# A change to a kernel

A Trainium2 kernel in raw Bass. Each change is traced through the code before it is run; then its result is given, and at the end why.

## The inputs

From the reference program:

~~~python
kernel_name = 'mk_sandwich_d1_jaxref_r8_afa092'
_drawn_inputs = setup_inputs
def setup_inputs(seed: int=0):
    np.random.seed(seed)
    _w = jnp.asarray
    def _L0_attn_setup():
        import jax, jax.numpy as jnp
        import numpy as np
        B, S, E, H = (4, 512, 128, 16)
        D = E // H
        def _phi(x):
            return jax.nn.elu(x) + 1.0
        key = jax.random.key(seed)
        k1, k2, k3 = jax.random.split(key, 3)
        x = jax.random.normal(k1, (B, S, E), dtype=jnp.float32)
        W_qkv = jax.random.normal(k2, (E, 3 * E), dtype=jnp.float32) * E ** (-0.5)
        b_qkv = jnp.zeros((3 * E,), dtype=jnp.float32)
        W_proj = jax.random.normal(k3, (E, E), dtype=jnp.float32) * E ** (-0.5)
        b_proj = jnp.zeros((E,), dtype=jnp.float32)
        return {'x': x, 'W_qkv': W_qkv, 'b_qkv': b_qkv, 'W_proj': W_proj, 'b_proj': b_proj}
    _L0_attn_in = _L0_attn_setup()
    def _L0_ffn_setup():
        import jax, jax.numpy as jnp
        import numpy as np
        EPS = 1e-05
        LN_EPS = 1e-05
        NUM_EXPERTS = 8
        TOP_K = 2
        HIDDEN = 128
        INTER = 256
        def _swiglu(x, wg, wu, wd):
            return jax.nn.silu(x @ wg) * (x @ wu) @ wd
        key = jax.random.key(seed)
        ks = jax.random.split(key, 10)
        B, S, H, I, E = (8, 512, HIDDEN, INTER, NUM_EXPERTS)
        std_h = 1.0 / np.sqrt(H)
        std_i = 1.0 / np.sqrt(I)
        return {'x': jax.random.normal(ks[0], (B, S, H), dtype=jnp.float32), 'ln_scale': jnp.ones((H,), dtype=jnp.float32), 'ln_bias': jnp.zeros((H,), dtype=jnp.float32), 'gate_w': jax.random.normal(ks[1], (E, H), dtype=jnp.float32) * 0.01, 'Wg': jax.random.normal(ks[2], (E, H, I), dtype=jnp.float32) * std_h, 'Wu': jax.random.normal(ks[3], (E, H, I), dtype=jnp.float32) * std_h, 'Wd': jax.random.normal(ks[4], (E, I, H), dtype=jnp.float32) * std_i, 'sWg': jax.random.normal(ks[5], (H, I), dtype=jnp.float32) * std_h, 'sWu': jax.random.normal(ks[6], (H, I), dtype=jnp.float32) * std_h, 'sWd': jax.random.normal(ks[7], (I, H), dtype=jnp.float32) * std_i}
    _L0_ffn_in = _L0_ffn_setup()
    _d = {'L0_attn_x': _L0_attn_in['x'], 'L0_attn_W_qkv': _L0_attn_in['W_qkv'], 'L0_attn_b_qkv': _L0_attn_in['b_qkv'], 'L0_attn_W_proj': _L0_attn_in['W_proj'], 'L0_attn_b_proj': _L0_attn_in['b_proj'], 'L0_ffn_ln_scale': _L0_ffn_in['ln_scale'], 'L0_ffn_ln_bias': _L0_ffn_in['ln_bias'], 'L0_ffn_gate_w': _L0_ffn_in['gate_w'], 'L0_ffn_Wg': _L0_ffn_in['Wg'], 'L0_ffn_Wu': _L0_ffn_in['Wu'], 'L0_ffn_Wd': _L0_ffn_in['Wd'], 'L0_ffn_sWg': _L0_ffn_in['sWg'], 'L0_ffn_sWu': _L0_ffn_in['sWu'], 'L0_ffn_sWd': _L0_ffn_in['sWd']}
    _x0 = _d['L0_attn_x']
    _d['L0_attn_x'] = jax.random.normal(jax.random.fold_in(jax.random.key(seed), 1), (8, 1024, 128), dtype=_x0.dtype)
    del _x0
    return _d
def setup_inputs(seed=0):
    import zlib
    import numpy as np
    out = dict(_drawn_inputs(seed))
    spreads = {'L0_attn_b_qkv': (0.0, 0.1),
     'L0_attn_b_proj': (0.0, 0.1),
     'L0_ffn_ln_scale': (1.0, 0.2),
     'L0_ffn_ln_bias': (0.0, 0.1)}
    factors = {}
    for name, (base, spread) in spreads.items():
        noise = np.random.default_rng([zlib.crc32(name.encode()), seed]).standard_normal(out[name].shape)
        drawn = base * np.exp(spread * noise) if base else spread * noise
        out[name] = jnp.asarray(drawn.astype(out[name].dtype))
    for name, factor in factors.items():
        out[name] = (out[name] * factor).astype(out[name].dtype)
    return out
~~~

## The kernel

This version passes the check below. Parts that the changes do not touch are left out, as marked.

~~~python
import concourse.bass as bass
from concourse import mybir
from contextlib import ExitStack
import itertools
import math
P = 128
E = 128
B, S = 8, 1024
NT = S // P
HEADS, D = 16, 8
INTER = 256
IC = INTER // P
NE = 8
TOK = B * S
W = 2 * P
CAP = TOK + W
ROW = E + 16
UNITS = 2 * TOK // W + NE
SLOTS = NE * CAP + NE * W
PADS = 2 * (NE * W + NE * W)
TILES = 2
WSLOTS = 4
XDEEP = 4
SLOTS_C = 4
LANES = 4
C_ADD_AT = (9, 14)
C_HELD_ADD_AT = (5, 11)
C_SCALE_ADD_AT = (3, 8)
C_GROUPS = ((0, 1, 8), (1, 2, 8), (3, 2, 8), (5, 2, 6), (7, 1, 4))
C_HELD = 3
QU = 8
GROUPS = UNITS // QU
HALF = QU // 2
HALVES = UNITS // HALF
YB = 4
STORED_FIRST = 2
FIRST = 5
WINDOW = 2
N1 = 32
N2 = UNITS - N1
J1 = N1 // QU
SEG = 3 * NE
FIRST_DONE = 48
SECOND_DONE = 64
LN_EPS = 1e-5
EPS = 1e-5
SHIFT = 17
WARM = 24
PHI_NEXT_AT = (20, 23)
PHI_1_AT = (5, 9, 13, 16, 20)
THIRD = 0.375
X_STATS_AT = (16, 17, 18, 19, 21, 22, 24, 25)
PHI_AT = (15, 17, 20, 23, 25, 26, 29)
WEIGHTS_AT = (17, 19, 22, 23, 24, 25, 27)
ROUTER_AT = tuple(range(43, 59))
PRODUCTS_AT = (40, 47, 58, 66)
SLOTS_AT = (59, 60, 61, 62)
RANK_AT = 4
FIRST_XNORM = 4
STAGES = 7
LATE = 2
STRAND = 6
SPLIT_STEP = 41
SEVENTH = B - 2
RANKS_OF = {5: SEVENTH, 21: B - 1}
T_AT = (14, 16)
LOGITS_AT = 18
COUNT_AT = 24
X_AHEAD = 3
SLOTS7_FROM = 5
MAIN_FROM = 5
ROUTER_FROM = 18
WEIGHTS_FROM = 21
SLOTS_FROM = 22
TABLE_FROM = 24
U_AFTER = 12
UT_AFTER = (14, 16)
EXP_AFTER = {4: SEVENTH, 20: B - 1}
SCATTER_AFTER = (4, 20)
MID = 8
PADS_AFTER = 27
TABLE1_AT = tuple(range(1, 36, 2))
C_LOAD_AT = (51, 53, 55, 57, 59)
C_FROM = 53
C_STRAND = 3
C_NORM_FROM = {0: 62, 1: 67}
C_NORM_STEP = 2
PACK_AT = 5
XNT_AT = 6
Q_AT = 6
XN_TILES = {1: range(0, 4), 2: range(4, 6), 4: range(6, 8)}
EXP_AT = 5
KEEP = 2 * NT * E + NT
def program(nc, x, w_qkv, b_qkv, w_proj, b_proj, ln_scale, ln_bias, gate_w, wg, wu, wd, swg, swu, swd, out):
    f32, f32r, bf16, i32 = mybir.dt.float32, mybir.dt.float32r, mybir.dt.bfloat16, mybir.dt.int32
    ALU, ACT, AX = mybir.AluOpType, mybir.ActivationFunctionType, mybir.AxisListType
# ... lines 97 to 99 left out
    wgu_dram = nc.dram_tensor("wgu_dram", (NE, P, 2 * INTER), f32, kind="Internal").ap()
    slots_dram = nc.dram_tensor("slots_dram", (SLOTS, ROW), f32, kind="Internal").ap()
    routed_dram = nc.dram_tensor("routed_dram", (2 * TOK + PADS, E), f32, kind="Internal").ap()
    routed_v = routed_dram[0:2 * TOK, :].rearrange("(b p t) f -> b p (t f)", b=B, p=P)
    ctx = ExitStack()
    with ctx:
        def sb(name, shape, dt=f32):
            return ctx.enter_context(nc.sbuf_tensor(name, shape, dt))
        def pb(name):
            return ctx.enter_context(nc.psum_tensor(name, [P, 512], f32))
        def sem(name):
            return ctx.enter_context(nc.semaphore(name))
# ... lines 112 to 284 left out
        def of(b, n, k=0):
            return b * n + k
        def is_int(b):
            return isinstance(b, int)
        def w_unit(i):
            return wgu[0][:, i % WSLOTS, :]
        def pair(b):
            places = [wgu[1][:, i * NE // 2:(i + 1) * NE // 2, :].rearrange("p e n -> p (e n)") for i in range(2)]
            places += [pad_rows[:, :, :].rearrange("p e n -> p (e n)")[:, 0:2 * NT * E], u_rows_[:, :, :, :].rearrange("p a t n -> p (a t n)")[:, 0:2 * NT * E]]
            return places[b % SLOTS_C].rearrange("p (t c n) -> p t c n", c=2, n=E)
        def late(b):
            return is_int(b) and b >= B - LATE
        def uT_at(b):
            return xnT if is_int(b) and b == B - 1 else uT
        def kept(b, a, z):
            return keep[:, ds(b, 1), a:z].rearrange("p b n -> p (b n)")
        def schedule(step):
            for s in range(B):
                step(s, s % 2)
        def u_bank(k, i):
            return bank_t[1 if is_int(k) and k == B - 1 else 1 - i]
        def x_bank(n):
            return bank_t[0 if n < N1 else n % 2]
        def y_bank(n):
            return bank_h[n % 2]
        def has(b):
            return not is_int(b) or 0 <= b < B
        block = ctx.enter_context(nc.Block())
        @block.sync
        def _(sp):
            def load_x(b):
                if b >= 2:
                    sp.wait_ge(x_loaded[b % 2], 16 * (b // 2))
                sp.dma_start(kept(b, 0, NT * E), x_v[b, :, :]).then_inc(x_loaded[b % 2], 16)
# ... lines 319 to 352 left out
            def load_weights(n):
                e = sp.value_load(unit_ei[0:1, n:n + 1], min_val=0, max_val=NE - 1)
                sp.dma_start(w_unit(n), wgu_dram[ds(e, 1), :, :].rearrange("e p n -> p (e n)")).then_inc(w_in[n % WSLOTS], 16)
            def load_unit(n):
                i = n % QU
                row = sp.value_load(unit_row[0:1, n:n + 1], min_val=0, max_val=SLOTS - W)
                sp.dma_start(xb[i // HALF][:, TILES * (i % HALF):TILES * (i % HALF) + TILES, :],
                             slots_dram[ds(row, W), :].rearrange("(p t) n -> p t n", t=TILES)).then_inc(xb_in[i], 16)
            def load_pads():
                sp.wait_ge(pads_ready, 1)
                for e in range(NE):
                    row = sp.value_load(pad_i[0:1, e:e + 1], min_val=0, max_val=NE * CAP - W)
                    sp.dma_start(slots_dram[ds(row, W), :].rearrange("(p t) n -> p (t n)", t=TILES),
                                 pad_rows[:, TILES * e:TILES * e + TILES, :].rearrange("p t n -> p (t n)")).then_inc(pads_in, 16)
            def load_pair(b):
                if b >= SLOTS_C:
                    sp.wait_ge(pair_read, b - SLOTS_C + 1)
                sp.dma_start(pair(b).rearrange("p t c n -> p (t c n)"), routed_v[b, :, :]).then_inc(pair_in[b % SLOTS_C], 16)
            def load_last_pair():
                sp.wait_ge(pair_read, B - SLOTS_C)
                for done, at in ((pair_in[(B - 1) % SLOTS_C], slice(0, NT * E)), (pair_in_2, slice(NT * E, 2 * NT * E))):
                    sp.dma_start(pair(B - 1).rearrange("p t c n -> p (t c n)")[:, at], routed_v[B - 1, :, at]).then_inc(done, 16)
            def store(b):
                sp.wait_ge(res_ready, b + 1)
                sp.dma_start(out_v[b, :, :], kept(b, 0, NT * E)).then_inc(stored, 16)
            def store_last():
                mid = NT // 2 * E
                for i, (a, z) in enumerate(((mid, 2 * mid), (0, mid))):
                    sp.wait_ge(res_ready, B + i)
                    sp.dma_start(out_v[B - 1, :, a:z], kept(B - 1, a, z)).then_inc(stored, 16)
            sp.wait_ge(table_ready, 1)
            sp.wait_ge(w_out, 32)
            for n in range(WSLOTS):
                load_weights(n)
            for lane in lane_out:
                sp.wait_ge(lane, 16 * (2 * NT // LANES) * FIRST)
            sp.wait_ge(xnT_ps, 2 * B)
            for n in range(HALF):
                load_unit(n)
            sp.wait_ge(sum_ps, B)
            for n in range(HALF, QU):
                load_unit(n)
            for n in range(UNITS - WSLOTS):
                sp.wait_ge(up_ps, n + 1)
                if n + WSLOTS == N1:
                    sp.wait_ge(table_ready, 2)
                load_weights(n + WSLOTS)
                if n == PADS_AFTER:
                    load_pads()
                if n % HALF == 0:
                    sp.wait_ge(yi_sb, n // HALF + 1)
                if n + QU < N1 or N1 <= n < UNITS - QU:
                    load_unit(n + QU)
                if n == N1 - 1:
                    sp.wait_ge(pads_in, 16 * NE)
                    for lane in lane_out:
                        sp.wait_ge(lane, 16 * (2 * NT // LANES) * B)
                    for i in range(QU):
                        load_unit(N1 + i)
                if n == C_LOAD_AT[0]:
                    for place in y_out:
                        for done in place:
                            sp.wait_ge(done, 16 * HALF * (FIRST_DONE // HALF // YB))
                if n in C_LOAD_AT:
                    load_pair(C_LOAD_AT.index(n))
            for place in y_out:
                for done in place:
                    sp.wait_ge(done, 16 * HALF * (SECOND_DONE // HALF // YB))
            for b in range(FIRST, B - 1):
                load_pair(b)
            for b in range(STORED_FIRST):
                store(b)
            for place in range(YB):
                for done in y_out[place]:
                    sp.wait_ge(done, 16 * HALF * len(range(place, HALVES, YB)))
            load_last_pair()
            for b in range(STORED_FIRST, B - 1):
                store(b)
            store_last()
            sp.wait_ge(stored, 16 * (B + 1))
        @block.gpsimd
        def _(pool):
            g = nc.gpsimd
            n = [0]
            def link(ins):
                n[0] += 1
                ins.then_inc(setup, 1)
            link(g.memset(ident[:, :], 0.0))
            link(g.memset(ones[:, :], 1.0))
            link(g.memset(ones_bf[:, :], 1.0))
# ... lines 443 to 463 left out
            link(g.iota(tok2[:, :].rearrange("p (b t) -> p b t", b=B), [[2 * S, B], [2, NT]], base=0, channel_multiplier=2 * NT, allow_small_or_imprecise_dtypes=True))
            link(g.iota(unit_no[:, :], [[1, UNITS]], base=0, channel_multiplier=0, allow_small_or_imprecise_dtypes=True))
            pool.wait_ge(setup, n[0])
            link(g.affine_select(out=ident[:, :], in_=ident[:, :], compare_op=ALU.not_equal, fill=1.0, base=0, pattern=[[-1, P]], channel_multiplier=1))
# ... lines 468 to 473 left out
            pool.wait_ge(zero_rows, 2)
            link(g.iota(spare_rows[:, :, E:E + 1], [[2, TILES * NE], [0, 1]], base=2 * TOK + 2 * NE * W, channel_multiplier=2 * TILES * NE, allow_small_or_imprecise_dtypes=True))
            link(g.iota(pad_rows[:, :, E:E + 1], [[2 * P, TILES * NE], [0, 1]], base=2 * TOK, channel_multiplier=2, allow_small_or_imprecise_dtypes=True))
            pool.wait_ge(setup, n[0])
            pool.sem_inc(spares, 1)
            pool.wait_ge(ew_loaded, 16 * (4 + NE))
            def scatter(k, par):
                pool.wait_ge(slots_ready, k + 1)
                for i in range(2 * NT):
                    t, c = divmod(i, 2)
                    at = k * 2 * NT + i
                    if (i % LANES if k < FIRST else i) == 0 and at:
                        for lane in lane_out:
                            pool.wait_ge(lane, 16 * (at // LANES))
                    if k >= FIRST and i >= WINDOW:
                        pool.wait_ge(lane_out[(at - WINDOW) % LANES], 16 * ((at - WINDOW) // LANES + 1))
                    g.indirect_dma_start(slots_dram, bass.IndirectOffsetOnAxis(ap=slot_i[par][:, c * NT + t:c * NT + t + 1], axis=0),
                                         u_row[par][:, t, :], None).then_inc(lane_out[i % LANES], 16)
            def scatter_y(n):
                h, k = n // HALF, n % HALF
                if k == 0:
                    pool.wait_ge(yi_sb, h + 1)
                for t in range(TILES):
                    pool.wait_ge(y_sb, TILES * n + t + 1)
                    at = TILES * k + t
                    g.indirect_dma_start(routed_dram, bass.IndirectOffsetOnAxis(ap=yi[:, h % (2 * YB), at:at + 1], axis=0), yb[h % YB][:, at, :], None).then_inc(y_out[h % YB][t], 16)
            for k in range(SEVENTH):
                scatter(k, k % 2)
            for n in range(SCATTER_AFTER[0]):
                scatter_y(n)
            scatter(SEVENTH, SEVENTH % 2)
            for n in range(*SCATTER_AFTER):
                scatter_y(n)
            scatter(B - 1, (B - 1) % 2)
            for n in range(SCATTER_AFTER[1], UNITS):
                scatter_y(n)
        @block.tensor
        def _(pe):
            mm = nc.tensor.matmul
            pe.wait_ge(consts, 1)
            def gate_sums():
                pe.wait_ge(setup_ps, 1)
                mm(bank_h[0][:, 0:NE], ones[:, :], gate_s[:, :], start=True, stop=True)
                mm(bank_h[0][:, NE:2 * NE], ln_bi_w[:, :], gate_t[:, :], start=True, stop=True).then_inc(setup_ps, 1)
            def attn(k, uses):
                pe.wait_ge(kvm_sb, of(k, 1, 1))
                pe.wait_ge(pq_sb, of(k, 2, 2))
                for i in uses:
                    if i < 2:
                        pe.wait_ge(pk_sb, of(k, 4, 4))
# ... lines 524 to 548 left out
            def queries(f):
                for i in range(2):
                    pe.wait_ge(xnT_sb, of(f, 2, i + 1))
                    if not is_int(f) or f > 0:
                        pe.wait_ge(att_sb, of(f, 4, i - 1))
                    if f == 0:
                        mm(bank_p[i][:, :], wqkv[:, 0:E], xnT[:, i * 512:(i + 1) * 512], start=True, stop=False)
                        pe.wait_ge(bias_set, 1)
                        mm(bank_p[i][:, :], bias_bf[:, 0:E], ones_bf[:, :], start=False, stop=True).then_inc(q_ps, 1)
                    else:
                        mm(bank_p[i][:, :], bias_bf[:, 0:E], ones_bf[:, :], start=True, stop=False)
                        mm(bank_p[i][:, :], wqkv[:, 0:E], xnT[:, i * 512:(i + 1) * 512], start=False, stop=True).then_inc(q_ps, 1)
# ... lines 561 to 577 left out
            def shared(m, par, stage, tiles=range(4)):
                half = 1 if stage in (3, 5, 6) else 0
                H = m * 2 + half
                k = par * 2 + half
                first = is_int(m) and m == 0 and half == 0
                def gate_up(c, which):
                    bank = ring[(k + 2 * c + which) % 4]
                    last = mm(bank[:, :], swgu[:, which * INTER + c * P:which * INTER + (c + 1) * P], uT_at(m)[:, half * 512:(half + 1) * 512], start=True, stop=True)
                    last.then_inc(sup_ps if which else sgate_ps, 1)
                if first and stage == 0:
                    pe.wait_ge(setup_ps, 3)
                if stage in (0, 3):
                    pe.wait_ge(uT_sb, of(m, 2, half + 1))
                    if half:
                        pe.wait_ge(shid_sb, of(m, 4, 1))
# ... lines 593 to 597 left out
                if stage in (2, 5):
                    gate_up(1, 0)
                    if not first:
                        pe.wait_ge(sy_sb, of(m, 2, half))
                    gate_up(1, 1)
                if stage in (4, 6):
                    pe.wait_ge(shid_sb, of(m, 4, 2 * half + 2))
                    for t in tiles:
                        for c in range(IC):
# ... lines 607 to 609 left out
            def transpose_u(k, par, uses):
                for i in uses:
                    pe.wait_ge(u_act if i else u_dve, of(k, 1, 1))
                    if i == 1 and has(k + 1):
                        pe.wait_ge(kvm_sb, of(k, 1, 2))
                    if i == 1 and k == B - 1:
                        pe.wait_ge(uT_sb, 2 * k + 1)
                    for t in range(4 * i, 4 * i + 4):
                        last = nc.tensor.transpose(u_bank(k, i)[:, (t % 4) * P:(t % 4 + 1) * P], u_row[par][:, t, 0:E], ident[:, :])
                    last.then_inc(uT_ps, 1)
            def logits(k):
                for t in range(NT):
                    if t % 4 == 0:
                        pe.wait_ge(uT_sb, of(k, 2, t // 4 + 1))
                    last = mm(bank_t[1][:, t * NE:(t + 1) * NE], uT_at(k)[:, t * P:(t + 1) * P], gate_c[:, :], start=True, stop=True)
                last.then_inc(logit_ps, 1)
            def ranks(m):
                pe.wait_ge(oh_ready, of(m, 1, 1))
                o = bank_t[1]
                if m in (FIRST, B - 1):
                    mm(o[:, 128:128 + NE], ones_bf[:, 0:P], total_bf[:, :], start=True, stop=True)
                oh = oh_bf[:, :, :].rearrange("p t e -> p (t e)")
                mm(o[:, 64:128], tri[:, :], oh, start=True, stop=False)
                for s in range(1, NT):
                    mm(o[:, 64 + s * NE:128], ones_bf[:, 0:P], oh[:, 0:(NT - s) * NE], start=False, stop=False)
                mm(o[:, 64:128], ones_bf[:, 0:P], total_bf[:, :].unsqueeze(1).to_broadcast([P, NT, NE]), start=False, stop=True).then_inc(rank_ps, 1)
# ... lines 636 to 660 left out
            def late_stages(m):
                for stage in range(STAGES):
                    shared(m, m % 2, stage)
            def last_batch(n):
                m = B - 1
                if n in T_AT:
                    transpose_u(m, m % 2, [T_AT.index(n)])
                if n == LOGITS_AT:
                    pe.wait_ge(uT_sb, 2 * B)
                    logits(m)
                if n in RANKS_OF:
                    ranks(RANKS_OF[n])
                if n == COUNT_AT:
                    pe.wait_ge(oh_ready, B + 1)
                    mm(bank_t[1][:, 128:128 + NE], ones_bf[:, 0:P], total_bf[:, :], start=True, stop=True).then_inc(cnt_ps, 1)
# ... lines 676 to 685 left out
            def load_pack(j):
                pe.reg_load(pack_reg, unit_pack[0:1, ds(j, 1)])
            def group_experts():
                at = {i: 3 * (i if i >= 0 else QU + 2 + i) for i in range(-2, QU)}
                number = pe.snap(pack_reg, min_val=0, max_val=(1 << 3 * (QU + 2)) - 1)
                return {i: ((number >> at[i]) & (NE - 1)).with_bounds(min_val=0, max_val=NE - 1) for i in at}
            def transpose_x(x_bank_, i, j):
                k = i % QU
                pe.wait_ge(xb_in[k], (j + i // QU) * 16 + 16)
                for t in range(TILES):
                    last = nc.tensor.transpose(x_bank_[:, t * P:(t + 1) * P], xb[k // HALF][:, TILES * (k % HALF) + t, 0:E], ident[:, :])
                last.then_inc(xbT_ps, 1)
            def gate_up(j, n_, i, first):
                pe.wait_ge(w_in[i % WSLOTS], j * (16 * QU // WSLOTS) + 16 * (i // WSLOTS) + 16)
                for bank, which, done, read in ((bank_g, 0, gate_ps, silu), (bank_p, 1, up_ps, hid_sb)):
                    if not first or i >= 2:
                        pe.wait_ge(read, n_ - 1)
                    for c in range(IC):
                        last = mm(bank[i % 2][:, c * W:(c + 1) * W], w_unit(i)[:, which * INTER + c * P:which * INTER + (c + 1) * P], xbT[:, i % XDEEP, :], start=True, stop=True)
                    last.then_inc(done, 1)
            def down(n_, i, e, first):
                if not first:
                    pe.wait_ge(y_sb, TILES * n_ - TILES)
                bank = bank_h[i % 2]
                for t in range(TILES):
                    for c in range(IC):
                        last = mm(bank[:, t * E:(t + 1) * E], hid[:, i % XDEEP, c * W + t * P:c * W + (t + 1) * P],
                                  wdn[:, ds(e, 1), c * E:(c + 1) * E].rearrange("p e n -> p (e n)"), start=c == 0, stop=c == IC - 1)
                last.then_inc(y_ps, 1)
            def group(j, one, first, final):
                e = group_experts()
                for i in range(QU):
                    n_ = j * QU + i
                    if one:
                        last_batch(n_)
                    if not (final and i >= QU - X_AHEAD):
                        pe.wait_ge(xbT_sb, n_ + 3 if one else n_ + 2)
                        transpose_x(bank_t[0 if one else (i + X_AHEAD) % 2], i + X_AHEAD, j)
                    pe.wait_ge(xbT_sb, n_ + 1)
                    gate_up(j, n_, i, first)
                    if i == PACK_AT and not final:
                        load_pack(j + 1)
                    if not first or i >= 2:
                        down(n_ - 2, (i - 2) % QU, e[i - 2], first and one and i < 4)
                return e
            def drain(j, e):
                for i in (QU - 2, QU - 1):
                    n_ = j * QU + i
                    pe.wait_ge(hid_sb, n_ + 1)
                    down(n_, i, e[i], False)
            load_pack(0)
            pe.wait_ge(sy_sb, 2 * (B - LATE))
            pe.wait_ge(att_sb, 4 * B)
            pe.wait_ge(uT_sb, 2 * (B - 1))
            for n in range(X_AHEAD):
                if n:
                    pe.wait_ge(xbT_sb, n)
                transpose_x(bank_t[0], n, 0)
            for j in range(J1):
                e = group(j, True, j * QU in (0, MID), j == J1 - 1)
                if (j + 1) * QU == MID:
                    drain(j, e)
                    pe.wait_ge(silu, MID)
                    pe.wait_ge(y_sb, TILES * MID)
                    late_stages(B - 2)
                    pe.wait_ge(sy_sb, 2 * (B - 1))
            drain(J1 - 1, e)
            pe.wait_ge(silu, N1)
            pe.wait_ge(y_sb, TILES * N1)
            late_stages(B - 1)
            pe.wait_ge(table_ready, 2)
            load_pack(J1)
            for n in range(X_AHEAD):
                if n >= 2:
                    pe.wait_ge(xbT_sb, N1 + n - 1)
                transpose_x(bank_t[n % 2], n, J1)
            pe.wait_ge(sy_sb, 2 * B)
            group(J1, False, True, False)
            with pe.Fori(J1 + 1, GROUPS - 1) as j:
                group(j, False, False, False)
            e = group(GROUPS - 1, False, False, True)
            drain(GROUPS - 1, e)
        @block.scalar
        def _(act):
            A = nc.scalar.activation
            def xnT_of(f):
                for i in range(2):
                    act.wait_ge(xnT_ps, of(f, 2, i + 1))
                    A(xnT[:, i * 512:(i + 1) * 512], bank_t[i][:, :], ACT.Copy).then_inc(xnT_sb, 1)
            def exps_q(f):
                for i in range(2):
                    act.wait_ge(q_ps, of(f, 2, i + 1))
                    A(q_e[:, i, :], bank_p[i][:, :], ACT.Exp, bias=minus1[:, 0:1]).then_inc(q_exp, 1)
            def exps_kv(f):
                for i in range(4):
                    act.wait_ge(kv_ps, of(f, 4, i + 1))
                    o = bank_p[i % 2][:, :].rearrange("p (h n) -> p h n", h=2)
                    A(v1[:, 2 * i:2 * i + 2, 0:E], o[:, :, E:2 * E], ACT.Copy)
                    A(k_e[:, i % 2, :, :], o[:, :, 0:E], ACT.Exp, bias=minus1[:, 0:1]).then_inc(kv_exp, 1)
            def silu_of(n):
                act.wait_ge(gate_ps, n + 1)
                A(act_g[n % XDEEP], bank_g[n % 2][:, :], ACT.Silu).then_inc(silu, 1)
            def u_of(k, par):
                act.wait_ge(norm_done, of(k, 1, 3))
                for t in range(NT // 2, NT):
                    ins = A(u_row[par][:, t, 0:E], kept(k, t * E, (t + 1) * E), ACT.Identity, bias=nb_r[par][:, t:t + 1], scale=r_r[par][:, NT + t:NT + t + 1])
                ins.then_inc(u_act, 1)
            def xn_of(f, par, tiles):
                act.wait_ge(norm_done, of(f, 1, 1))
                for t in tiles:
                    ins = A(xn[:, t, 0:E], kept(f, t * E, (t + 1) * E), ACT.Identity, bias=nb_r[par][:, NT + t:NT + t + 1], scale=r_r[par][:, 2 * NT + t:2 * NT + t + 1])
                if t == (NT - 1 if f else NT // 2 - 1):
                    ins.then_inc(xn_act, 1)
            def router_exp(m):
                act.wait_ge(r_ready, of(m, 1, 1))
                A(r_exp[:, :, :], r_in[:, :, :], ACT.Exp).then_inc(r_done, 1)
            def uT_of(k, i):
                if i:
                    A(u_row[k % 2][:, :, E], tok2[:, k * NT:(k + 1) * NT], ACT.Copy)
                act.wait_ge(uT_ps, of(k, 2, i + 1))
                A(uT_at(k)[:, i * 512:(i + 1) * 512], u_bank(k, i)[:, :], ACT.Copy).then_inc(uT_sb, 1)
            def step(s, par):
                if has(s):
                    exps_q(s)
                if has(s - 2) and not late(s - 2):
                    shared(s - 2, par, STAGES - 1)
                if has(s):
                    exps_kv(s)
                k = s - 1
                if has(k):
                    u_of(k, 1 - par)
                    uT_of(k, 0)
                own = has(k) and not late(k)
                for stage in range(STAGES):
                    if has(s + 1) and stage == XNT_AT:
# ... lines 821 to 829 left out
            def shared(m, par, stage):
                half = 1 if stage in (3, 5, 6) else 0
                k = par * 2 + half
                if stage in (0, 2, 3, 5):
                    c = 1 if stage in (2, 5) else 0
                    act.wait_ge(sgate_ps, of(m, 4, 2 * half + c + 1))
                    if not (is_int(m) and m == 0 and half == 0):
                        act.wait_ge(shid_sb, of(m, 4, 2 * half + c - 1))
                    A(act_s[:, c, :], ring[(k + 2 * c) % 4][:, :], ACT.Silu).then_inc(ssilu, 1)
                if stage in (4, 6):
                    act.wait_ge(sy_ps, of(m, 2, half + 1))
                    A(kept(m, (NT + 4 * half) * E, (NT + 4 * half + 4) * E), ring[k % 4][:, :], ACT.Copy).then_inc(sy_sb, 1)
            def late_stages(m):
                for stage in range(STAGES):
                    shared(m, m % 2, stage)
            def last_batch(n):
                m = B - 1
                if n == U_AFTER:
                    u_of(m, m % 2)
                if n in UT_AFTER:
                    uT_of(m, UT_AFTER.index(n))
                if n in EXP_AFTER:
                    router_exp(EXP_AFTER[n])
# ... lines 853 to 861 left out
            def x_of(n):
                act.wait_ge(xbT_ps, n + 1)
                A(xbT[:, n % XDEEP, :], x_bank(n)[:, 0:W], ACT.Copy).then_inc(xbT_sb, 1)
            def y_of(n):
                h, k = n // HALF, n % HALF
                act.wait_ge(y_ps, n + 1)
                if k == 0:
                    if h >= YB:
                        for done in y_out[h % YB]:
                            act.wait_ge(done, 16 * HALF * (h // YB))
                    else:
                        act.wait_ge((sum_ps, attn_ps, setup_ps, x1_done)[h], (B, 4 * B, 3, B)[h])
                for t in range(TILES):
                    at = TILES * k + t
                    A(yb[h % YB][:, at, :], y_bank(n)[:, t * E:(t + 1) * E], ACT.Copy, scale=yw[:, h % (2 * YB), at:at + 1]).then_inc(y_sb, 1)
            def c_norm(g):
                first, batches, act_tiles = C_GROUPS[g]
                act.wait_ge(rc_ready, g + 1)
                for h in range(batches):
                    for t in range(act_tiles):
                        y = kept(first + h, (NT + t) * E, (NT + t + 1) * E)
                        at = slice(h * NT + t, h * NT + t + 1)
                        ins = A(y, y, ACT.Identity, bias=shift[:, g % 2, at], scale=r_c[:, g % 2, at])
                        if t == act_tiles - 1:
                            ins.then_inc(y_normed, 1)
                        yield
            def units(a, z):
                for n in range(a, a + X_AHEAD):
                    x_of(n)
                for n in range(a, z):
                    if n == MID:
                        y_of(n - 2)
                        y_of(n - 1)
                        act.wait_ge(hid_sb, MID)
                        late_stages(B - 2)
                        act.wait_ge(shid_sb, 4 * (B - 1))
                    if n + X_AHEAD < z:
                        x_of(n + X_AHEAD)
                    silu_of(n)
                    if n >= a + 2 and n not in (MID, MID + 1):
                        y_of(n - 2)
                    last_batch(n)
                    for g in early_norm:
                        if n >= C_NORM_FROM[g]:
                            for _ in range(C_NORM_STEP):
                                next(early_norm[g], None)
                y_of(z - 2)
                y_of(z - 1)
            early_norm = {g: c_norm(g) for g in C_NORM_FROM}
            act.wait_ge(shid_sb, 4 * (B - LATE))
            act.wait_ge(pq_sb, 2 * B)
            units(0, N1)
            act.wait_ge(hid_sb, N1)
            late_stages(B - 1)
            act.wait_ge(shid_sb, 4 * B)
            units(N1, UNITS)
            for g in range(len(C_GROUPS)):
                for _ in early_norm[g] if g in early_norm else c_norm(g):
                    pass
        @block.vector
        def _(dv):
            v = nc.vector
            base, n = [0], [0]
            def inc(ins):
                n[0] += 1
                ins.then_inc(dve, 1)
                return n[0]
            def wait(k=None):
                dv.wait_ge(dve, base[0] + (n[0] if k is None else k))
            def link(ins):
                inc(ins)
                wait()
# ... lines 934 to 958 left out
            def tile_stats(src, st):
                for t in range(NT):
                    k = inc(v.bn_stats(st(t), src(t)))
                    if t < NT - 1:
                        yield
                return k
# ... lines 965 to 1010 left out
            def phi(f):
                for i in range(2):
                    dv.wait_ge(q_exp, of(f, 2, i + 1))
                    v.scalar_tensor_tensor(out=pqT[:, i * 512:(i + 1) * 512], in0=q_e[:, i, :], scalar=1.0, in1=bank_p[i][:, :],
                                           op0=ALU.min, op1=ALU.max).then_inc(pq_sb, 1)
                    yield
                for i in range(4):
                    dv.wait_ge(kv_exp, of(f, 4, i + 1))
                    v.scalar_tensor_tensor(out=pk[:, 2 * i:2 * i + 2, :], in0=k_e[:, i % 2, :, :], scalar=1.0,
                                           in1=bank_p[i % 2][:, :].rearrange("p (h n) -> p h n", h=2)[:, :, 0:E],
                                           op0=ALU.min, op1=ALU.max).then_inc(pk_sb, 1)
                    yield
                dv.wait_ge(sum_ps, of(f, 1, 1))
# ... lines 1024 to 1027 left out
            def hidden(n):
                dv.wait_ge(silu, n + 1)
                dv.wait_ge(up_ps, n + 1)
                v.tensor_tensor(hid[:, n % XDEEP, :], act_g[n % XDEEP], bank_p[n % 2][:, :], ALU.mult).then_inc(hid_sb, 1)
            def products(m, par):
                for half in range(2):
                    for c in range(2):
                        count = of(m, 4, 2 * half + c + 1)
                        dv.wait_ge(ssilu, count)
                        dv.wait_ge(sup_ps, count)
                        if not (is_int(m) and m == 0):
                            dv.wait_ge(sy_ps, of(m, 2, half - 1))
                        v.tensor_tensor(hid_s[:, half, c, :], act_s[:, c, :], ring[(par * 2 + half + 2 * c + 1) % 4][:, :], ALU.mult).then_inc(shid_sb, 1)
                        yield
            def attention(f):
# ... lines 1043 to 1054 left out
            def residual(k, par):
                x1 = kept(k, 0, NT * E).rearrange("p (t n) -> p t n", n=E)
                for t in range(NT):
                    last = v.scalar_tensor_tensor(out=x1[:, t, :], in0=att[:, t, :], scalar=r_a[:, t:t + 1], in1=kept(k, t * E, (t + 1) * E), op0=ALU.mult, op1=ALU.add)
                    if t < NT - 1:
                        yield
                last.then_inc(x1_done, 1)
                v.scalar_tensor_tensor(out=kept(k, 2 * NT * E, KEEP), in0=mean_a[:, :], scalar=-0.5, in1=r_a[:, :], op0=ALU.mult, op1=ALU.mult)
                yield
                dv.wait_ge(x1_done, of(k, 1, 1))
                dv.sem_inc(dve_passed, 1)
                yield from tile_stats(lambda t: x1[:, t, :], lambda t: st_r[par][:, t, :])
            def x_stats(g, par):
                dv.wait_ge(x_loaded[par], (g - par) * 8 + 16)
                dv.sem_inc(dve_passed, 1)
                yield from tile_stats(lambda t: kept(g, t * E, (t + 1) * E), lambda t: st_r[par][:, NT + t, :])
                yield
# ... lines 1072 to 1103 left out
            def att_norm(f):
                k = yield from tile_stats(lambda t: att[:, t, :], lambda t: st_a[:, t, :])
                yield from moments(st_a[:, :, :], mean_a[:, :], sum_a[:, :], gap_a[:, :], ve_a[:, :], E * LN_EPS, k)
                yield from rsqrt(r_a[:, :], ve_a[:, :], nt_a[:, :])
            def bc(a):
                return a.unsqueeze(2).to_broadcast([P, NT, NE])
            def per_e(a):
                return a.unsqueeze(1).to_broadcast([P, NT, NE])
# ... lines 1112 to 1199 left out
            def main(s, par):
                if has(s - 1):
                    yield from residual(s - 1, 1 - par)
                    yield from norms(s - 1, s + 1 if has(s + 1) else None, 1 - par)
                    yield from u_rows(s - 1, 1 - par)
                if has(s):
                    yield from attention(s)
                    yield from att_norm(s)
            def x_first(g, par):
                yield from x_stats(g, par)
                yield from norms(None, g, par)
                if g == 1:
                    yield from x_stats(g + 1, 1 - par)
            def nothing():
                return iter(())
# ... lines 1215 to 1282 left out
            def table2():
# ... lines 1284 to 1327 left out
                wait(c)
                yield from numbers(N1, UNITS)
            def closing(m, tail):
                yield from slots(m, m % 2)
                for _ in tail:
                    yield
                dv.wait_ge(slots_ready, B)
                v.tensor_copy(total_bf[:, :], total[:, :]).then_inc(oh_ready, 1)
                yield
            def second_last(m):
                yield from slots(m, m % 2)
                yield from weights(m, m % 2)
            def some(strand, count):
                for _ in range(count):
                    next(strand)
                    yield
            phi_1 = phi(1)
            def step(s, par):
                phis = phi_1 if s == 1 else phi(s) if has(s) else nothing()
                side = [(phis, PHI_1_AT if s == 1 else PHI_AT),
                        (x_first(1, 1) if is_int(s) and s == 0 else x_stats(s + 2, par) if has(s + 2) else nothing(), X_STATS_AT),
                        (weights(s - 2, par) if has(s - 2) and not late(s - 2) else nothing(), WEIGHTS_AT),
                        (router(s - 1, 1 - par) if has(s - 1) else nothing(), ROUTER_AT),
                        (slots(s - 1, 1 - par) if has(s - 1) and s <= SEVENTH else nothing(), SLOTS_AT),
                        (products(s - 1, 1 - par) if has(s - 1) and not late(s - 1) else nothing(), PRODUCTS_AT),
                        (table1() if s == FIRST + 2 else nothing(), TABLE1_AT)]
                if is_int(s) and s == 0:
# ... lines 1355 to 1357 left out
                for i, _ in enumerate(main(s, par)):
# ... lines 1359 to 1363 left out
                    yield i
                assert s <= SEVENTH or not any(next(strand, None) for strand, _ in side)
                for strand, _ in side:
                    for _ in strand:
# ... lines 1368 to 1371 left out
            for t in range(NT // 2, NT):
                last = v.tensor_scalar(xn[:, t, 0:E], kept(0, t * E, (t + 1) * E), r_r[0][:, 2 * NT + t:2 * NT + t + 1], nb_r[0][:, NT + t:NT + t + 1], ALU.mult, ALU.add)
            last.then_inc(xn_dve, 1)
            for _ in weights_setup():
                pass
            for s in range(B - 1):
                for _ in step(s, s % 2):
                    pass
            seventh = step(B - 1, (B - 1) % 2)
            for i in seventh:
                if i == SPLIT_STEP - 1:
                    break
            def tails(h):
                j, half, place = h // 2, h % 2, h % (2 * YB)
                x_ = xb[half]
                for k in range(half * HALF, (half + 1) * HALF):
                    dv.wait_ge(xb_in[k], j * 16 + 16)
                if h >= 2 * YB:
                    for done in y_out[h % YB]:
                        dv.wait_ge(done, 16 * HALF * (h // YB - 1))
                own = unit_ef[:, h * HALF:(h + 1) * HALF].unsqueeze(2).to_broadcast([P, HALF, TILES])
                c = inc(v.tensor_tensor(other[:, place, :].rearrange("p (u t) -> p u t", t=TILES), x_[:, :, E + 1].rearrange("p (u t) -> p u t", t=TILES), own, ALU.not_equal))
                yield
                wait(c)
                c = inc(v.tensor_tensor(yw[:, place, :], other[:, place, :], x_[:, :, E + 3], ALU.mult))
                yield
                wait(c)
                inc(v.tensor_tensor(yi[:, place, :], other[:, place, :], x_[:, :, E], ALU.add))
                c = inc(v.tensor_tensor(yw[:, place, :], yw[:, place, :], x_[:, :, E + 2], ALU.add))
                yield
                wait(c)
                dv.sem_inc(yi_sb, 1)
                yield
            def unit(n):
                if n % HALF == 0:
                    for _ in tails(n // HALF):
                        pass
                hidden(n)
# ... lines 1410 to 1424 left out
            def last_sums():
                b, g = B - 1, last_g
                shared = kept(b, NT * E, 2 * NT * E).rearrange("p (t n) -> p t n", n=E)
                for h, done, count in ((0, pair_in[b % SLOTS_C], 16 * (b // SLOTS_C + 1)), (1, pair_in_2, 16)):
                    at = slice(h * NT // 2, (h + 1) * NT // 2)
                    dv.wait_ge(done, count)
                    v.tensor_tensor(pair(b)[:, at, 0, :], pair(b)[:, at, 0, :], pair(b)[:, at, 1, :], ALU.add).then_inc(pair_sum, 1)
                    dv.wait_ge(pair_sum, B + h)
                    v.tensor_tensor(shared[:, at, :], shared[:, at, :], pair(b)[:, at, 0, :], ALU.add).then_inc(pair_read, 1)
                    dv.wait_ge(pair_read, B + h)
                    for t in range(h * NT // 2, (h + 1) * NT // 2):
                        c_last[g % 2] = inc(v.bn_stats(st_of[g % 2][:, t, :], shared[:, t, :]))
# ... lines 1437 to 1450 left out
            def c_norm(g):
                first, batches, act_tiles = C_GROUPS[g]
                dv.wait_ge(rc_ready, g + 1)
                for h in range(batches):
                    for t in range(act_tiles, NT):
                        y = kept(first + h, (NT + t) * E, (NT + t + 1) * E)
                        at = slice(h * NT + t, h * NT + t + 1)
                        inc(v.tensor_scalar(y, y, r_c[:, g % 2, at], shift[:, g % 2, at], ALU.mult, ALU.add))
            def c_add(g, k):
                first, batches, _ = C_GROUPS[g]
                for b in range(first, first + batches):
                    wait(k)
                    dv.wait_ge(y_normed, b + 1)
                    v.tensor_tensor(kept(b, 0, NT * E), kept(b, 0, NT * E), kept(b, NT * E, 2 * NT * E), ALU.add).then_inc(res_ready, 1)
                    yield
# ... lines 1466 to 1468 left out
            def last_stage():
                yield from c_sums(0)
                for g in range(C_HELD):
                    sums = c_sums(g + 1) if g + 1 < C_HELD else iter(())
                    adds = c_add(0, n[0]) if g == C_HELD - 1 else iter(())
                    for i, _ in enumerate(c_scale(g)):
                        next(sums, None)
                        if i in C_ADD_AT:
                            next(adds, None)
                        yield
                    for strand in (adds, sums):
                        for _ in strand:
                            yield
                yield True
                sums, adds = c_sums(C_HELD), itertools.chain(c_add(1, n[0]), c_add(2, n[0]))
                for i, _ in enumerate(sums):
                    if i in C_HELD_ADD_AT:
                        next(adds)
                    yield
                for i, _ in enumerate(c_scale(C_HELD)):
                    if i in C_SCALE_ADD_AT:
                        next(adds)
                    yield
                for _ in adds:
                    yield
                c_norm(C_HELD)
                adds = c_add(C_HELD, n[0])
                last_sums()
                for i, _ in enumerate(c_scale(last_g)):
                    if i in C_SCALE_ADD_AT:
                        next(adds)
                c_norm(last_g)
                normed, mid = n[0], NT // 2 * E
                for a, z in ((mid, 2 * mid), (0, mid)):
                    if a:
                        wait(normed)
                    else:
                        dv.wait_ge(y_normed, B)
                    v.tensor_tensor(kept(B - 1, a, z), kept(B - 1, a, z), kept(B - 1, NT * E + a, NT * E + z), ALU.add).then_inc(res_ready, 1)
                yield
            m = B - 1
            tail = weights(m, m % 2)
            pieces = [(0, seventh, min(RANKS_OF)), (SLOTS7_FROM, second_last(SEVENTH), T_AT[0]), (MAIN_FROM, main(B, B % 2), T_AT[0]),
                      (ROUTER_FROM, router(m, m % 2), max(RANKS_OF)), (WEIGHTS_FROM, some(tail, 4), N1),
                      (SLOTS_FROM, closing(m, tail), COUNT_AT), (TABLE_FROM, table2(), PADS_AFTER)]
            dv.wait_ge(sy_ps, 2 * (B - LATE))
            def strand(n_):
                steps = STRAND
                while pieces and n_ >= pieces[0][0] and steps:
                    steps -= 1
                    if next(pieces[0][1], pieces) is pieces:
                        assert n_ < pieces[0][2]
                        pieces.pop(0)
            for n_ in range(N1):
                unit(n_)
                strand(n_)
                if n_ == MID - 1:
                    dv.wait_ge(y_ps, MID)
                    for _ in products(B - 2, B % 2):
                        strand(n_)
                    dv.wait_ge(sy_ps, 2 * (B - 1))
            assert not pieces
            dv.wait_ge(y_ps, N1)
            for _ in products(B - 1, (B - 1) % 2):
                pass
            dv.wait_ge(sy_ps, 2 * B)
            rest = last_stage()
            held = False
            for n_ in range(N1, UNITS):
                unit(n_)
                for _ in range(C_STRAND):
                    if n_ >= C_FROM and not held:
                        held = next(rest)
            for _ in rest:
                pass
_INS = ['L0_attn_x', 'L0_attn_W_qkv', 'L0_attn_b_qkv', 'L0_attn_W_proj', 'L0_attn_b_proj', 'L0_ffn_ln_scale',
        'L0_ffn_ln_bias', 'L0_ffn_gate_w', 'L0_ffn_Wg', 'L0_ffn_Wu', 'L0_ffn_Wd', 'L0_ffn_sWg', 'L0_ffn_sWu', 'L0_ffn_sWd']
def kernel(**inputs):
    import numpy as _np
    import concourse.bacc as _bacc
    from concourse import mybir as _mybir
    from concourse.bass_utils import run_bass_kernel_spmd as _run
    nc = _bacc.Bacc("TRN2", target_bir_lowering=False, num_devices=1)
    arrays, args = {}, []
    for name in _INS:
        a = _np.ascontiguousarray(inputs[name])
        arrays[f"in_{name}"] = a
        args.append(nc.dram_tensor(f"in_{name}", a.shape, _mybir.dt.from_np(a.dtype), kind="ExternalInput").ap())
    args.append(nc.dram_tensor("out_dram", (B, S, E), _mybir.dt.float32, kind="ExternalOutput").ap())
# ... lines 1558 to 1561 left out
~~~

## The check

Each version is built for the chip and then run in the instruction-level simulator with its race detector on. The run must end, and the outputs must be finite and agree with the reference within bounds. A version can fail by a data race, a semaphore race, a deadlock, NaN or inf, wrong values, a read of memory that it has not written, or a refusal by the build. The simulator fills memory that was never written with NaN and refuses most reads of bytes that still belong to an earlier tile.

## Change 1, to the kernel above

~~~diff
--- before.py
+++ after.py
@@ -37,6 +37,7 @@
 FIRST = 5
 WINDOW = 2
 N1 = 32
+LAST = 2 * TOK // W + NE - 1
 N2 = UNITS - N1
 J1 = N1 // QU
 SEG = 3 * NE
@@ -392,7 +393,7 @@
             sp.wait_ge(sum_ps, B)
             for n in range(HALF, QU):
                 load_unit(n)
-            for n in range(UNITS - WSLOTS):
+            for n in range(LAST - WSLOTS):
                 sp.wait_ge(up_ps, n + 1)
                 if n + WSLOTS == N1:
                     sp.wait_ge(table_ready, 2)
@@ -401,7 +402,7 @@
                     load_pads()
                 if n % HALF == 0:
                     sp.wait_ge(yi_sb, n // HALF + 1)
-                if n + QU < N1 or N1 <= n < UNITS - QU:
+                if n + QU < N1 or N1 <= n < LAST - QU:
                     load_unit(n + QU)
                 if n == N1 - 1:
                     sp.wait_ge(pads_in, 16 * NE)
@@ -424,7 +425,7 @@
                 store(b)
             for place in range(YB):
                 for done in y_out[place]:
-                    sp.wait_ge(done, 16 * HALF * len(range(place, HALVES, YB)))
+                    sp.wait_ge(done, 16 * len([n for n in range(LAST) if n // HALF % YB == place]))
             load_last_pair()
             for b in range(STORED_FIRST, B - 1):
                 store(b)
@@ -505,7 +506,7 @@
             for n in range(*SCATTER_AFTER):
                 scatter_y(n)
             scatter(B - 1, (B - 1) % 2)
-            for n in range(SCATTER_AFTER[1], UNITS):
+            for n in range(SCATTER_AFTER[1], LAST):
                 scatter_y(n)
         @block.tensor
         def _(pe):
@@ -714,11 +715,12 @@
                 last.then_inc(y_ps, 1)
             def group(j, one, first, final):
                 e = group_experts()
-                for i in range(QU):
+                units = LAST - (GROUPS - 1) * QU if final else QU
+                for i in range(units):
                     n_ = j * QU + i
                     if one:
                         last_batch(n_)
-                    if not (final and i >= QU - X_AHEAD):
+                    if not (final and i >= units - X_AHEAD):
                         pe.wait_ge(xbT_sb, n_ + 3 if one else n_ + 2)
                         transpose_x(bank_t[0 if one else (i + X_AHEAD) % 2], i + X_AHEAD, j)
                     pe.wait_ge(xbT_sb, n_ + 1)
@@ -728,8 +730,8 @@
                     if not first or i >= 2:
                         down(n_ - 2, (i - 2) % QU, e[i - 2], first and one and i < 4)
                 return e
-            def drain(j, e):
-                for i in (QU - 2, QU - 1):
+            def drain(j, e, units=QU):
+                for i in (units - 2, units - 1):
                     n_ = j * QU + i
                     pe.wait_ge(hid_sb, n_ + 1)
                     down(n_, i, e[i], False)
@@ -764,7 +766,7 @@
             with pe.Fori(J1 + 1, GROUPS - 1) as j:
                 group(j, False, False, False)
             e = group(GROUPS - 1, False, False, True)
-            drain(GROUPS - 1, e)
+            drain(GROUPS - 1, e, LAST - (GROUPS - 1) * QU)
         @block.scalar
         def _(act):
             A = nc.scalar.activation
@@ -914,7 +916,7 @@
             act.wait_ge(hid_sb, N1)
             late_stages(B - 1)
             act.wait_ge(shid_sb, 4 * B)
-            units(N1, UNITS)
+            units(N1, LAST)
             for g in range(len(C_GROUPS)):
                 for _ in early_norm[g] if g in early_norm else c_norm(g):
                     pass
@@ -1384,7 +1386,7 @@
             def tails(h):
                 j, half, place = h // 2, h % 2, h % (2 * YB)
                 x_ = xb[half]
-                for k in range(half * HALF, (half + 1) * HALF):
+                for k in range(half * HALF, min((half + 1) * HALF, LAST - j * QU)):
                     dv.wait_ge(xb_in[k], j * 16 + 16)
                 if h >= 2 * YB:
                     for done in y_out[h % YB]:
@@ -1534,7 +1536,7 @@
             dv.wait_ge(sy_ps, 2 * B)
             rest = last_stage()
             held = False
-            for n_ in range(N1, UNITS):
+            for n_ in range(N1, LAST):
                 unit(n_)
                 for _ in range(C_STRAND):
                     if n_ >= C_FROM and not held:
~~~

### Trace

1. Hunks in order.
 - New constant `LAST = 2 * TOK // W + NE - 1`.
 - Sync: the weight loop runs to `LAST - WSLOTS`, and `load_unit` runs under `n < LAST - QU`. These touch `wgu[0]`, `xb`, `w_in` and `xb_in`.
 - Sync: the final `y_out` targets are computed per place.
 - Pool: the last `scatter_y` range ends at `LAST`.
 - PE: `group` uses a shorter `units` when `final`, and `drain` gains a `units` argument. Banks are `bank_t`, `bank_g`, `bank_p` and `bank_h`.
 - ACT: `units(N1, LAST)`.
 - DVE: `tails` waits on fewer `xb_in`, and the last loop is `range(N1, LAST)`.

2. Numbers. TOK = 8192, so 2·TOK/W = 64, UNITS = 72, LAST = 71, GROUPS = 9, HALVES = 18 and N1 = 32. The change drops unit 71 only. Is a real unit lost? Expert counts c_e sum to 16384 = 64·256. Each ceil(c_e/256) exceeds c_e/256 by less than 1, so eight of them sum to less than 72, that is at most 71. Even a count of floor + 1 per expert reaches 72 only when every c_e is a multiple of 256. The first 32 units come from FIRST = 5 batches. Those hold 10240 entries = 40·256, which gives at least 33 full units, so filling the first 32 with full units costs nothing against the bound. `table1`, `table2` and `numbers` are partly left out, so the placing of spare units at the tail is not printed. The arithmetic and the constant `UNITS = 2 * TOK // W + NE` agree with it.

3. Sync weight loads. n = 0..66 gives `load_weights(4..70)`. Middle trip n = 28: n + 4 = 32 = N1, so the wait on `table_ready` 2 stays. Last trip n = 66 waits for `up_ps` 67 and loads unit 70 into slot 2, whose previous tenant was unit 66. `w_in[2]` gets units 2, 6, ..., 70: 18 loads, 288. PE at j = 8, i = 6 waits for 8·32 + 16·1 + 16 = 288. Slot 3 has 17 loads, 272, and PE at i = 3 waits for 256 + 0 + 16 = 272. Equal in both.

4. Sync unit loads. For N1 <= n < 63, n = 32..62 loads 40..70. Units 32..39 come at n = 31. `xb_in[6]` receives 9 increments of 16, 144 in all; `xb_in[7]` receives 8, 128. Does anyone still await 144 on `xb_in[7]`? PE `transpose_x` at j = 8 reaches k = 6 at most (step 6). DVE `tails(17)` has j = 8, half = 1 and range(4, min(8, 71 - 64 = 7)), which is 4, 5, 6. At h = 16 the range is (0, min(4, 7)), which is 0..3. At h = 15, j = 7, it is min(8, 71 - 56 = 15) = 8, so it waits for 128 on `xb_in[7]`. No wait for a missing increment is left. Other sync waits inside the loop, such as `yi_sb` at n = 64 (17) and the pair loads at n ≤ 59, still occur.

5. What does `tails(17)` read in the unloaded place? It takes all of `x_[:, :, E + 1]`, E + 3, E and E + 2, including tiles 6 and 7 of `xb[1]`. These hold unit 63, which the same DVE waited for in `tails(15)`. They are therefore written and ordered, and no later DMA writes them because unit 71 is never loaded. `unit_ef[:, 68:72]` is inside the 72-unit numbering. The results land in `yw` and `yi` at place 1, positions 6 and 7. Their readers would be `y_of(71)` and `scatter_y(71)`, both removed, so stale values reach nothing.

6. PE final group. `units` = 71 - 64 = 7, so i = 0..6. Transposes run while i < 4 and cover units 67, 68, 69 and 70; units 64..66 were transposed by group 7 at i = 5..7 through `i // QU` = 1. Banks `bank_t[(i + 3) % 2]` match `x_bank(n)` = `bank_t[n % 2]` because 8 is even: unit 70 uses bank 0 on both sides. The wait at i = 3, `xbT_sb` ≥ 69, means unit 68 has left bank 0 before unit 70 enters it. `gate_up` at n_ = 70 waits on `silu` and `hid_sb` ≥ 69, so unit 68 has been consumed.

7. PE downs. In the group, i = 0..6 does `down` for units 62..68, with e[-2]..e[4]. `drain(8, e, 7)` has i = 5, 6: units 69 and 70, e[5] and e[6], and waits `hid_sb` 70 and 71. Banks are `bank_h[1]` and `bank_h[0]`, matching `y_bank(69)` and `y_bank(70)`. `down(70)` waits for `y_sb` ≥ 138, which is units 0..68 copied out. The other `drain` calls keep 6 and 7, and the `Fori` body has `final` False, so its `units` is 8.

8. ACT. `units(32, 71)`: `x_of` 32..34, then up to n + 3 = 70 at n = 67. `silu_of` covers 32..70. `y_of` covers 30 + 2..68 in the loop, then `y_of(69)` and `y_of(70)`. `xbT_ps` ends at 71 and `x_of(70)` wants 71. `gate_ps` likewise is 71 and 71. `y_ps` ends at 71 and `y_of(70)` wants 71. At h = 17, n = 68, `y_of` waits `y_out[1]` ≥ 16·4·4 = 256: halves 1, 5, 9 and 13 give 16 units, met.

9. Could the shorter ACT loop drop a norm? `early_norm[0]` has 8 steps from n = 62 at two a trip and finishes by n = 65. `early_norm[1]` has 16 steps; from 67 to 70 it takes 8 where it took 10 earlier. The remainder is drained by `for _ in early_norm[g]` after `units`, so `y_normed` is complete and in order.

10. DVE. n_ = 32..70: `hidden(70)` waits for `silu` 71 and `up_ps` 71. The interleaved stage gets at most 18·3 = 54 turns from n_ = 53 instead of at most 57, and fewer if `held` is set first; `for _ in rest` runs whatever remains. Can this make a cycle with ACT? ACT's `rc_ready` waits at n = 62 and 67 come at the same loop points as before, and DVE turns at n_ ≤ 70 are in unchanged positions. Work past the loop comes after DVE's last `hid_sb`, so PE and ACT can finish all 71 units without it. DVE's later `y_normed` waits are met by ACT's final loop, whose `rc_ready` needs come from earlier DVE groups in the same order. `c_sums` and `c_scale` are partly left out; nothing printed ties them to unit 71.

11. Pool and final sync targets. `scatter_y(20..70)`: at n = 68 it waits `yi_sb` 18, supplied by `tails(17)` in `unit(68)`. `scatter_y(70)` waits `y_sb` 142 = 2·71. Each unit adds 16 to both semaphores of its place. Place 0 has halves 0, 4, 8, 12, 16: 20 units, 320. Place 1 has 1, 5, 9, 13, 17 with the last holding three: 19 units, 304. Places 2 and 3 have 16 units each, 256. The comprehension gives exactly these full totals, so `load_last_pair` is behind every scatter. The earlier pair loads use 192 for units below 48 and 256 for units below 64, both unaffected.

12. Do removed waits expose a buffer? Sync leaves its loop at `up_ps` 67 instead of 68. It then waits on `y_out` and loads pairs into `wgu[1]`, `pad_rows` and `u_rows_`. `w_unit` reads `wgu[0]`, so live weights are not touched. `pair_read` still guards reuse. No new operand or shape reaches an engine.

13. Weighing. All semaphore totals match at 71 units. The riskiest access is the DVE read of tiles 6 and 7 in `xb[1]` without a new load. It is closed by the `tails(15)` wait and by the absence of readers of its results. The residual risk is the unseen numbering of spare units, against which the bound of 71 stands. The forecast is a pass.

Verdict before the run: it passes the check (chance of passing: 92 in 100).

### Result

The version deadlocked.

~~~text
DeadlockException: Deadlock detected!
simulate(): machine quiescent with 29 timeline(s) still parked — deadlock:
  core 0 I-1181: parked on SemWait { wait: SyncWait { sync_type: semaphore, id: 127, ant_name: Some("up_ps"), wait_mode: sem_ge_imm, wait_value: Some(31), wait_reg: None }, receive_overhead_ns: 0 }
  core 0 I-3151: parked on SemWait { wait: SyncWait { sync_type: semaphore, id: 143, ant_name: Some("y_sb"), wait_mode: sem_ge_imm, wait_value: Some(53), wait_reg: None }, receive_overhead_ns: 8 }
  core 0 I-5573: parked on SemWait { wait: SyncWait { sync_type: semaphore, id: 142, ant_name: Some("silu"), wait_mode: sem_ge_imm, wait_value: Some(29), wait_reg: None }, receive_overhead_ns: 29 }
  core 0 I-7186: parked on SemWait { wait: SyncWait { sync_type: semaphore, id: 129, ant_name: Some("xbT_ps"), wait_mode: sem_ge_imm, wait_value: Some(32), wait_reg: None }, receive_overhead_ns: 8 }
[cut]
~~~

## Trying a fix

The printed waits are sync's `up_ps` 31, pool's `y_sb` 53 (`scatter_y(26)`), DVE's `silu` 29 (`hidden(28)`) and ACT's `xbT_ps` 32, which is `x_of(31)` at n = 28; the rest is cut. `final` is also true for group 3, through `j == J1 - 1`. The new `units = LAST - (GROUPS - 1) * QU if final else QU` makes it 7 there too. PE transposes only up to unit 30, so `xbT_ps` stops at 31. ACT stops before `silu_of(28)`, and PE's `gate_up` for unit 30 needs `silu` 29, leaving `up_ps` at 30. Group 3 must keep eight units. `one` tells the two final groups apart without testing the loop value `j`; `final` must stay true there to stop its look-ahead. Both printed `drain` calls for N1 and the tail already have the right counts.

~~~diff
--- before.py
+++ after.py
@@ -716,5 +716,5 @@
             def group(j, one, first, final):
                 e = group_experts()
-                units = LAST - (GROUPS - 1) * QU if final else QU
+                units = LAST - (GROUPS - 1) * QU if final and not one else QU
                 for i in range(units):
                     n_ = j * QU + i
~~~

Group 3 again runs i = 0..7: it transposes units 27 to 31, so `xbT_ps` reaches 32, and `up_ps` reaches 32 before `drain(J1 - 1, e)`. Group 8 has `one` False and keeps seven units, matching `range(N1, LAST)` and the shortened drain. No count or buffer is added. The remaining risk is the left-out unit numbering or a wait in left-out lines tied to unit 71, which the first deadlock would have hidden. The bound of 71 used units makes a pass likely. Chance of passing: 88 in 100.

The patched version passed the check.

The run confirms that keeping eight units in group 3 cures the deadlock; the patched version was not run on a chip. Nothing of the change is given up and no order is added. The try's "DVE's `silu` 29 (`hidden(28)`)" is unsupported: the message names no engine. PE's `gate_up` waits for the same count, and I-5573, between Pool's I-3151 and ACT's I-7186, is likely PE's.

## Why change 1 failed

A flag that two calls set takes a new effect at both. In the earlier kernel `final` only stopped the transposes ahead of the last three units and skipped `load_pack`, which suited the end of either phase. The loop itself was `range(QU)` whatever the flag, and this kept PE's count equal to that of ACT's `units(0, N1)`. A chip would likely hang too, since no instruction that can still be reached supplies the missing increment.

The trace in hindsight. Step 6 treated "PE final group" as `group(8)` alone. Step 7 dismissed only the `Fori` body: "has `final` False, so its `units` is 8". Neither listed every caller of `group`. The printed loop `for j in range(J1):` passes `j == J1 - 1` as `final`, and j = 3 in the new expression gives 7 at once, against ACT's `units(0, N1)`.

Step 7's remark that the other `drain` calls keep 6 and 7 was a missed cue. After a seven-unit group, which issues `down` up to unit 28, `drain(J1 - 1, e)` would do units 30 and 31 and skip 29.

Step 2's "The change drops unit 71 only" was false, since PE's loop also drops unit 31. Step 13's "All semaphore totals match at 71 units" was false, and so were the totals of 71 in step 8 and step 10's claim that PE and ACT can finish all 71 units. The index ranges and targets for the second phase in steps 3, 4, 8 and 11 recount correctly, but they did not test the first phase's end.

To carry over. When a change gives an existing flag a new effect on a loop's length, evaluate it at every call that can set the flag, and compare the resulting producer count with each consumer's count at the end of each phase.
